# A change to a kernel

A Trainium2 kernel in raw Bass. Each change is traced through the code before it is run; then its result is given, and at the end why.

## The inputs

From the reference program:

~~~python
kernel_name = 'mk_audio_tower_d1_tok_audfeat768_r4_b19ad9'
~~~

The reference program's inputs, by name, type and shape:

~~~text
x: float32 [32, 125, 192]
L0_tok_w: float32 [192, 1]
L0_tok_b: float32 [1]
L0_attn_w_qkv: float32 [576, 192]
L0_attn_b_qkv: float32 [576]
L0_attn_w_proj: float32 [192, 192]
L0_attn_b_proj: float32 [192]
L0_attn_sw_qkv: float32 [576]
L0_attn_sw_proj: float32 [192]
L0_attn_s_a1: float32 [1]
L0_attn_s_attn: float32 [1]
L0_attn_s_a2: float32 [1]
L0_attn_s_a3: float32 [1]
L0_ffn_scale: float32 [192]
L0_ffn_gate_w: float32 [16, 192]
L0_ffn_gate_b: float32 [16]
L0_ffn_w1: float32 [16, 192, 384]
L0_ffn_b1: float32 [16, 384]
L0_ffn_w2: float32 [16, 192, 192]
L0_ffn_b2: float32 [16, 192]
~~~

## The kernel

This version passes the check below. Parts that the changes do not touch are left out, as marked.

~~~python
from contextlib import ExitStack
import numpy as np
import concourse.bass as bass
from concourse import mybir
ALU = mybir.AluOpType
ACT = mybir.ActivationFunctionType
AX = mybir.AxisListType.X
F32 = mybir.dt.float32
F16 = mybir.dt.float16
BF16 = mybir.dt.bfloat16
I8 = mybir.dt.int8
I16 = mybir.dt.int16
I32 = mybir.dt.int32
U16 = mybir.dt.uint16
B, N, C = 32, 125, 192
KEEP = 88
H, DH = 12, 16
E, FF = 16, 192
T = B * KEEP
TT = T // 128
NQ = B // 4
NT = 3 * NQ
MAIN = 96
TAIL = 32
HC = 3
CA, CB = 128, C - 128
XS = 16.0
WS = 64.0
# ... lines 29 to 34 left out
def audio_tower(nc, x, tok_w, tok_b, w_qkv, b_qkv, w_proj, b_proj, sw_qkv, sw_proj, s_a1, s_attn,
                s_a2, s_a3, ffn_scale, gate_w, gate_b, w1, b1, w2, b2, out):
    ctx = ExitStack()
    with ctx:
# ... lines 39 to 45 left out
        base_dram = nc.dram_tensor("base_rows", (T, C), F32, kind="Internal").ap()
        arena = sb("arena", [128, B * C], F32)
# ... lines 48 to 69 left out
        xsel = sb("xsel", [128, NT, C], F32)
        w1s = sb("w1s", [128, 4, E, 2 * FF], F16)
        w2s = sb("w2s", [128, 4, E, C], F16)
        tT = sb("tT", [128, 3, T], F16)
        tE = sb("tE", [128, T], F16)
# ... lines 75 to 84 left out
        S_ratio = sb("S_ratio", [128, H, KEEP], U16)
        S_rb = sb("S_rb", [128, H, KEEP], BF16)
        S_p = sb("S_p", [128, H, KEEP], I16)
# ... lines 88 to 95 left out
        WA = sb("WA", [128, 768 + C], F16)
        WD = sb("WD", [128, 768 + C], F16)
# ... lines 98 to 100 left out
        idh = sb("idh", [128, 128], F16)
# ... lines 102 to 112 left out
        one_row = sb("one_row", [128, 1], F32)
# ... lines 114 to 124 left out
        mv = sb("mv", [128, NT, 2], F32)
        mv2 = sb("mv2", [128, NT, 2], F32)
        rs = sb("rs", [128, 6, NT], F32)
        b2s = sb("b2s", [MAIN, C], F16)
        stage_in = [stage, tT[:, :, :].rearrange("p a b -> p (a b)").bitcast(F32)[:, 0:3072].rearrange("p (e x) -> p e x", e=2)]
        w_nat = tE[0:MAIN, :].bitcast(F32)[:, 0:6 * C].rearrange("p (j c) -> p j c", j=6)
# ... lines 131 to 133 left out
        w_wide = pTs[0:MAIN, :, :].rearrange("p a b -> p (a b)").bitcast(F16).rearrange("p (j c) -> p j c", j=6)
# ... lines 135 to 145 left out
        aw = [carve([2, 2 * FF], F16, 2) for _ in range(2)]
        aT = [carve([2, 384], F16, 2) for _ in range(2)]
# ... lines 148 to 152 left out
        tw = pTs[:, :, :].rearrange("p a b -> p (a b)")[:, 0:3 * 2 * C].bitcast(F16).rearrange("p (i c) -> p i c", i=3)
        used[0] = 0
        based = [carve([3, C], F32, 4) for _ in range(2)]
        flat = stage[:, :, :].rearrange("p a b -> p (a b)")
        offs = [0]
        def cut(width):
            offs[0] += TT * width
            return flat[:, offs[0] - TT * width:offs[0]].rearrange("p (t w) -> p t w", t=TT)
# ... lines 161 to 164 left out
        fwide = S_sq[:, :, :].rearrange("p a b -> p (a b)")[:, 0:TT * 48].bitcast(F16).rearrange("p (t r) -> p t r", t=TT)
        extra = sb("extra", [128, 3 * E + C], F32)
        stb = sb("stb", [128, NT, 6], F32)
        pS = pb("pS", [128, 4, 512], F32)
        pP = pb("pP", [128, 2, 1024], BF16)
        pO = pb("pO", [128, 512], F32)
        pX = pb("pX", [128, 512], F32)
        proj_ps = pP[:, 1, 512:896].bitcast(F32)
        s_all = pS[:, :, 0:HC * KEEP]
        u_all = S_u[:, :, :].rearrange("p (j c) m -> p j (c m)", j=4)
        xsel_ps = [pS[:, 2 * i:2 * i + 2, :].rearrange("p b (t c) -> p (b t) c", t=2)[:, 0:3, 0:C] for i in range(2)]
        bc_ps = [pO[:, 0:4 * N].rearrange("p (b n) -> p b n", b=4), pX[:, 0:4 * N].rearrange("p (b n) -> p b n", b=4)]
        wT_ps = [pP[:, i, :].bitcast(F16) for i in range(2)]
        wpT_ps = pS[:, 3, :].bitcast(BF16)[:, 0:HC * C].rearrange("p (c n) -> p c n", c=HC)
        xT_ps = pX[:, 0:C].bitcast(F16).rearrange("p (k n) -> p k n", k=3)
        v_ps = pX[0:MAIN, 0:2 * C].rearrange("p (b c) -> p b c", b=2)
        first_ps = [pX] + [pS[:, j, :] for j in range(4)] + [pO]
# ... lines 182 to 188 stand in the diff
        names = """tok_loaded small_loaded pads_zeroed nat_loaded nat8 nat_wide zeroed wt_ps wt_done consts
            iota_ready masks_ready
            scored score_ready diag_ready bcast tied ranked picked gathered evac_x stat_a stat_b var1 root1 rstd1
            norm1 high1 low1 pool_steps xT_tail xr_filled xr_drained qk_cast v_8 v_cast
# ... lines 193 to 199 stand in the diff
            h_ready g_done l_done gs_ready a_ready hi_ready lo_ready aT_filled aTs_ready mm2_done
            res_ready""".split()
        s = {n: sem(n) for n in names}
        x_loaded = [sem(f"x_loaded{i}") for i in range(4)]
        stage_loaded = [sem(f"stage_loaded{i}") for i in range(2)]
        base_loaded = [sem(f"base_loaded{i}") for i in range(2)]
        out_stored = [sem(f"out_stored{i}") for i in range(2)]
        base_saved = [sem(f"base_saved{i}") for i in range(2)]
# ... lines 208 to 213 left out
        def tile_slots(eng, slot):
# ... lines 215 to 219 left out
            for st in range(15, NT + 3):
                slot(st, st, st // 3)
        def pair_slots(eng, slot):
            for st in range(16):
                slot(st, st, 0)
            with eng.Fori(1, TT // 2) as i:
                for st in range(16):
                    slot(st + 16, i * 16 + st, i)
            for st in range(16, 19):
                slot(st + 16 * (TT // 2 - 1), 8 * TT + st - 16, TT // 2)
        block = ctx.enter_context(nc.Block())
        @block.sync
        def _(sp):
            def small(dst, src):
                sp.dma_start(dst, src, allow_slow_non_contiguous=True).then_inc(s["small_loaded"], 16)
            sp.dma_start(wtok[:, :], tok_w.rearrange("c o -> o c").partition_broadcast(N) if False else
                         tok_w.rearrange("c o -> (o c)").partition_broadcast(N)).then_inc(s["tok_loaded"], 16)
            for g in range(4):
                sp.dma_start(x_in[:, 8 * g:8 * g + 8, :],
# ... lines 239 to 241 left out
            sp.dma_start(w_nat, w_qkv.rearrange("(j p) c -> p j c", p=MAIN)).then_inc(s["nat_loaded"], 16)
            sp.dma_start(wp_nat, w_proj.rearrange("(j p) c -> p j c", p=MAIN)).then_inc(s["nat_loaded"], 16)
# ... lines 244 to 250 left out
            sp.wait_ge(s["pads_zeroed"], 2)
# ... lines 252 to 255 left out
            sp.wait_ge(s["extra_zero"], 1)
            gT = gate_w.rearrange("e c -> c e")
            for dst, src in ((extra[:, 0:E], gT[0:CA]), (extra[0:CB, E:2 * E], gT[CA:C]),
                             (extra[64:64 + CB, E:2 * E], gT[CA:C]),
# ... lines 260 to 263 left out
                sp.dma_start(dst, src, allow_slow_non_contiguous=True).then_inc(s["extra_loaded"], 16)
            def load_pair(r, e):
                st, two = stage_in[r], bass.ds(e, 2)
                loads = [(st[:, :, 0:384], w1[two, 0:CA, :]), (st[:, :, 768:960], w2[two, 0:CA, :])]
                for p in (0, 64):
                    loads += [(st[p:p + CB, :, 384:768], w1[two, CA:C, :]), (st[p:p + CB, :, 960:1152], w2[two, CA:C, :])]
                for dst, src in loads:
                    sp.dma_start(dst, src.rearrange("e k f -> k e f")).then_inc(stage_loaded[r], 16)
                for p in (64, 96):
                    sp.dma_start(st[p:p + 1, :, 1152:1536], b1[two, :].unsqueeze(0)).then_inc(stage_loaded[r], 16)
            sp.wait_ge(s["zeroed"], 7)
            for r in range(2):
                load_pair(r, 2 * r)
            with sp.Fori(1, E // 4) as i:
                for r in range(2):
                    sp.wait_ge(s["stage_low"], i * 20 + 10 * (r - 1))
                    load_pair(r, i * 4 + 2 * r)
            for q in range(NQ):
                r = q % 2
                sp.wait_ge(s["base_ready"], 3 * (q + 1))
                row = 4 * KEEP * q
                sp.dma_start(base_dram[row:row + 3 * KEEP].rearrange("(i p) c -> p i c", p=KEEP),
                             based[r][0:KEEP, :, :]).then_inc(base_saved[r], 16)
                row += 3 * KEEP
                sp.dma_start(base_dram[row:row + 64].rearrange("(i p) c -> p i c", p=TAIL),
# ... lines 289 to 296 stand in the diff
                sp.dma_start(base_in[r], base_dram[bass.ts(t, 128), :]).then_inc(base_loaded[r], 16)
            def store(r, t, count):
                sp.wait_ge(s["res_ready"], count)
                sp.dma_start(out_rows[bass.ts(t, 128), :], res[r]).then_inc(out_stored[r], 16)
            for r in range(2):
                sp.sem_inc(out_stored[r], 16)
                load_base(r, r)
            with sp.Fori(0, TT // 2 - 1) as i:
# ... lines 305 to 307 left out
            for r in range(2):
                store(r, TT - 2 + r, TT - 1 + r)
            for r in range(2):
                sp.wait_ge(out_stored[r], 16 * TT // 2 + 16)
        @block.gpsimd
        def _(pool):
# ... lines 314 to 316 left out
            for t in (idf, idh, idb):
# ... lines 318 to 321 left out
            for t in (idf, idh, idb):
# ... lines 323 to 328 left out
            for t in (WA, WD, stage[:, :, 1152:1536], stage_in[1][:, :, 1152:1536], vq[0], vq[1], wp_wide):
                pool.memset(t[tuple([slice(None)] * len(t.shape))], 0.0).then_inc(s["zeroed"], 1)
            def low_extra():
                pool.wait_ge(s["extra_high"], 4)
                for done, (dst, a, b) in enumerate(((gws[:, 1, :], extra[:, 0:E], gws[:, 0, :]),
                                                    (gws[0:CB, 3, :], extra[0:CB, E:2 * E], gws[0:CB, 2, :]),
# ... lines 335 to 338 left out
            def low_expert(m, e, r, half):
                st, done = stage_in[r][:, half, :], m * 10 + 5 * half
                pool.wait_ge(s["stage_high"], m * 3 + 3)
                for k_, (rows, kind, ws, at, width) in enumerate(((slice(0, 128), 0, w1s, 0, 384), (slice(0, CB), 2, w1s, 384, 384),
                                                                  (slice(96, 128), 3, w1s, 1152, 384), (slice(0, 128), 0, w2s, 768, C),
                                                                  (slice(0, CB), 2, w2s, 960, C))):
# ... lines 345 to 359 left out
            for g in range(NQ + 3):
                if g < NQ:
# ... lines 362 to 393 left out
            def slot(st, n, q):
                i, rn = st % 3, (st // 3 + 1) % 2
                if 2 <= st <= NT + 1:
# ... lines 397 to 401 left out
                if st == 22:
                    pool.wait_ge(s["nat8"], 8)
                    pool.wait_ge(s["oq_ready"], n - 1)
                    pool.memset(tE[64:128, :], 0.0).then_inc(s["te_ones"], 1)
                    for m, p in enumerate((64, 96)):
                        pool.wait_ge(s["te_ones"], m + 1)
                        pool.memset(tE[p:p + 1, :], XS).then_inc(s["te_ones"], 1)
                    pool.wait_ge(s["te_ones"], 3)
                if i == 0 and st < NT:
                    for half in range(2):
                        low_expert(q, q * 2 + half, st // 3 % 2, half)
                if st // 3 + 1 < NQ:
# ... lines 414 to 418 left out
                if i == 2 and st // 3 + 2 < NQ:
                    low_x(q + 2)
            tile_slots(pool, slot)
            for q in range(NQ):
                pool.wait_ge(s["scaled2"], q + 1)
                pool.wait_ge(s["high2"], q + 1)
                low_halves(pool, tw, ts_, s["low2"])
            pool.wait_ge(s["te_ones"], 3)
            pool.wait_ge(s["fw_high"], 2)
            pool.tensor_tensor(fwide[:, :, 32:32 + E], fw2[:, :, :], fwide[:, :, 0:E],
                               ALU.subtract).then_inc(s["fw_low"], 1)
        @block.scalar
        def _(act):
            act.wait_ge(s["zeroed"], 7)
            act.wait_ge(s["nat8"], 8)
            act.activation(w_wide[:, :, 0:C], w_i8, ACT.Copy).then_inc(s["nat_wide"], 1)
            act.activation(w_wide[:, :, C:256], w_i8[:, :, CA:C], ACT.Copy).then_inc(s["nat_wide"], 1)
            for j in range(2):
                act.activation(wp_wide[:, j, :, 0:DH], wp_i8[:, j, :].rearrange("p (h d) -> p h d", d=DH),
                               ACT.Copy).then_inc(s["nat_wide"], 1)
            act.wait_ge(s["wt_ps"], 3)
            for dst, src in ((WA, wT_ps[0]), (WD, wT_ps[1])):
                act.activation(dst[:, 0:768].rearrange("p (g d) -> p g d", d=32)[:, :, 0:DH],
                               src[:, 0:2 * C].rearrange("p (g d) -> p g d", d=DH), ACT.Copy).then_inc(s["wt_done"], 1)
                act.activation(dst[:, 768:768 + C], src[:, 2 * C:3 * C], ACT.Copy).then_inc(s["wt_done"], 1)
            act.activation(WpT[:, :, :], wpT_ps, ACT.Copy).then_inc(s["wt_done"], 1)
            def high_extra():
                act.wait_ge(s["extra_scaled"], 1)
                for dst, src in ((gws[:, 0, :], extra[:, 0:E]), (gws[:, 2, :], extra[:, E:2 * E]),
                                 (gws[64:128, 3, :], extra[64:128, 2 * E:3 * E]), (b2s[:, :], extra[0:MAIN, 3 * E:])):
                    act.activation(dst, src, ACT.Copy).then_inc(s["extra_high"], 1)
            def high_bias(m, e, r):
                act.wait_ge(s["bias_scaled"], m + 1)
                act.activation(w1s[64:128, 3, bass.ds(e, 2), :], stage_in[r][64:128, :, 1152:1536],
                               ACT.Copy).then_inc(s["stage_high"], 1)
                act.wait_ge(s["stage_scaled"], m + 1)
                act.activation(w2s[:, 0:4:2, bass.ds(e, 2), :].rearrange("p k e f -> p e k f"),
                               stage_in[r][:, :, 768:1152].rearrange("p e (k f) -> p e k f", k=2),
                               ACT.Copy).then_inc(s["stage_high"], 1)
            def high_w1(e, r):
                act.activation(w1s[:, 0:4:2, bass.ds(e, 2), :].rearrange("p k e f -> p e k f"),
                               stage_in[r][:, :, 0:768].rearrange("p e (k f) -> p e k f", k=2),
                               ACT.Copy).then_inc(s["stage_high"], 1)
            for q in range(NQ):
                act.wait_ge(s["gathered"], q + 1)
# ... lines 464 to 481 stand in the diff
                act.wait_ge(s["norm1"], 3 * q + 3)
                act.activation(xw[:, :, 0:C], xn[:, :, :], ACT.Copy).then_inc(s["high1"], 1)
            def quant_qk(q, c, bank=pX):
                act.wait_ge(s["xr_filled"], 11 * q + (4 + c))
                if c == 0:
                    act.wait_ge(s["qk_cast"], 6 * q)
                act.activation(qk8[:, c, :], bank[:, 0:384], ACT.Identity, scale=qkA[:, c:c + 1],
                               bias=qkB[:, c:c + 1]).then_inc(s["xr_drained"], 1)
            def quant_scores(n):
                act.wait_ge(s["scores_ready"], n + 1)
                act.activation(u_all, s_all, ACT.Identity, scale=k(K_UQ)).then_inc(s["u_ready"], 1)
            act.wait_ge(s["consts"], 1)
            high_x(0)
            for c in range(6):
                quant_qk(0, c, first_ps[c])
            high_x(1)
            quant_scores(0)
            def slot(st, n, q):
                i, nxt = st % 3, st // 3 + 1 < NQ
                if st < NT:
                    act.wait_ge(s["w_ready"], n + 1)
                    act.wait_ge(s["pow_ready"], n)
# ... lines 504 to 529 stand in the diff
                        act.wait_ge(s["o_ready"], n - 1)
                    act.activation(pTs[0:KEEP, 0:8, :].rearrange("p h n -> p (h n)"), pP[0:KEEP, 0, :],
                                   ACT.Copy).then_inc(s["pTs_ready"], 1)
                    act.wait_ge(s["pT_ready"], 2 * n)
# ... lines 534 to 550 stand in the diff
            tile_slots(act, slot)
            act.wait_ge(s["var2"], 1)
# ... lines 553 to 563 stand in the diff
            act.wait_ge(s["fw_zero"], 1)
            for col in (0, 64):
                act.activation(fwide[:, :, col:col + E], fw2[:, :, :], ACT.Copy).then_inc(s["fw_high"], 1)
            for g in range(3):
                act.wait_ge(s["fwT_filled"], g + 1)
                m = min(8, TT - 8 * g)
                act.activation(fwT[:, 1024 * g:1024 * g + 128 * m], fwT_psum[g][:, 0:128 * m],
                               ACT.Copy).then_inc(s["fwT_ready"], 1)
            def pair(st, p, it):
                r = st % 2
                if 1 <= st <= 8 * TT:
# ... lines 575 to 577 left out
                    act.activation(aw[1 - r][:, :, 0:FF], act_f, ACT.Copy).then_inc(s["hi_ready"], 1)
                if st < 8 * TT:
# ... lines 580 to 583 left out
                if 2 <= st <= 8 * TT + 1:
# ... lines 585 to 587 left out
                    act.activation(aT[r], aT_ps[r], ACT.Copy).then_inc(s["aTs_ready"], 1)
            pair_slots(act, pair)
        @block.vector
        def _(dve):
            chain = [0]
            def link(ins):
                chain[0] += 1
                ins.then_inc(s["dve_chain"], 1)
                dve.wait_ge(s["dve_chain"], chain[0])
            dve.wait_ge(s["tok_loaded"], 16)
            for b in range(B):
# ... lines 599 to 602 left out
                dve.tensor_tensor_reduce(junk[b % 10], x_in[:, b, :], wtok[:, :], 1.0, 0.0, ALU.mult, ALU.add,
# ... lines 604 to 606 left out
            dve.tensor_scalar(scoreb[:, :], score[:, :], sc[0:N, 0:1], None, ALU.add).then_inc(s["score_ready"], 1)
# ... lines 608 to 614 left out
            def constants():
# ... lines 616 to 626 left out
                link(dve.tensor_tensor(k(K_X), kf[:, 13:14], kf[:, 16:17], ALU.add))
                link(dve.reciprocal(k(K_IX), k(K_X)))
                link(dve.tensor_scalar(k(K_GB), k(K_IX), -0.5, 0.5, ALU.mult, ALU.add))
# ... lines 630 to 638 left out
                link(dve.memset(one_row[:, :], 0.0))
                for p in (64, 96):
                    link(dve.memset(one_row[p:p + 1, :], 1.0))
                link(dve.tensor_scalar(one_ws[:, :], one_row[:, :], WS, None, ALU.mult))
# ... lines 643 to 649 left out
                dve.tensor_scalar(extra[:, :], extra[:, :], WS, None, ALU.mult).then_inc(s["extra_scaled"], 1)
                dve.memset(kf[:, 20:21], 0.0).then_inc(s["consts"], 1)
            def stats_x(q):
                dve.wait_ge(s["evac_x"], q + 1)
                for i in range(3):
# ... lines 655 to 657 left out
                    dve.bn_stats(st6[:, i, :], xsel[:, n, :]).then_inc(s["stat_a"], 1)
# ... lines 659 to 663 left out
            for g in range(NQ):
# ... lines 665 to 671 left out
                for j in range(4):
                    b = 4 * g + j
                    dve.wait_ge(s["tied"], b + 1)
                    dve.scalar_tensor_tensor(junk[5 + b % 5][:, 0:N], bc_ps[g % 2][0:N, j, :], scoreb[:, b:b + 1],
                                             junk[b % 5][:, 0:N], ALU.is_gt, ALU.add,
# ... lines 677 to 681 left out
            for q in range(NQ - 4, NQ):
                stats_x(q)
            dve.wait_ge(s["stat_b"], NT)
            dve.tensor_scalar(rs[:, 0, :], mv[:, :, 1], LN_EPS, None, ALU.add).then_inc(s["var1"], 1)
            dve.wait_ge(s["root1"], 1)
            link(dve.reciprocal(rs[:, 2, :], rs[:, 1, :]))
            link(dve.tensor_scalar(rs[:, 3, :], rs[:, 2, :], XS, None, ALU.mult))
            def norm_x(q):
                for i in range(3):
                    if i == 0:
                        dve.wait_ge(s["low1"], 2 * q)
                    dve.tensor_scalar(xn[:, i, :], xsel[:, 3 * q + i, :], mv[:, 3 * q + i, 0:1],
                                      rs[:, 3, bass.ds(3 * q + i, 1)], ALU.subtract, ALU.mult).then_inc(s["norm1"], 1)
# ... lines 695 to 703 left out
            def quant_v(q, h, first):
# ... lines 705 to 707 left out
                dve.tensor_tensor(v8[0:MAIN, 2 * h:2 * h + 2, :], vacc[0:MAIN],
                                  vB[0:MAIN, :].unsqueeze(1).broadcast_to([MAIN, 2, C]), ALU.add).then_inc(s["v_8"], 1)
            dve.wait_ge(s["gathered"], NQ)
# ... lines 711 to 717 left out
            def slot(st, n, q):
                i, nxt = st % 3, st // 3 + 1 < NQ
                m = n - 3
                if st < NT:
# ... lines 722 to 727 left out
                    dve.scalar_tensor_tensor(S_w[:, :, :], S_u[:, :, :], k(K_C),
                                             negmx[:, :].unsqueeze(2).broadcast_to([128, H, KEEP]), ALU.add,
                                             ALU.add).then_inc(s["w_ready"], 1)
                if st >= 3:
                    dve.wait_ge(s["proj_ready"], n - 2)
# ... lines 733 to 738 stand in the diff
                    dve.wait_ge(s["y_ready"], n)
                    dve.wait_ge(s["sum1_ready"], n)
                    if st >= 2:
                        dve.wait_ge(s["rb_ready"], n - 1)
                    dve.tensor_tensor(S_ratio[:, :, :], S_sq[:, :, :], esum1[:, :].unsqueeze(2).broadcast_to([128, H, KEEP]),
# ... lines 744 to 753 left out
                if nxt and i == 0:
                    evac_xT(q + 1, 1)
                if st >= 3:
                    dve.wait_ge(s["pr_a"], n - 2)
                    dve.tensor_tensor(pr8[:, :], pr[:, :], pB[:, :], ALU.add).then_inc(s["pr_b"], 1)
                if st < NT:
                    dve.wait_ge(s["g_ready"], n + 1)
                    dve.wait_ge(s["sq_ready"], n)
                    dve.scalar_tensor_tensor(S_rho[:, :, :], S_g[:, :, :], k(K_X), S_w[:, :, :], ALU.mult,
                                             ALU.subtract).then_inc(s["rho_ready"], 1)
                    dve.wait_ge(s["e_ready"], n)
# ... lines 765 to 778 stand in the diff
                if st >= 3:
                    dve.wait_ge(s["pr_b"], n - 2)
                    dve.scalar_tensor_tensor(xsel[:, m, :], pr8[:, :], sc[:, 4:5], xsel[:, m, :], ALU.mult,
                                             ALU.add).then_inc(s["resid"], 1)
                if nxt and i == 2:
                    quant_v(q + 1, 1, False)
                if i == 2 and st // 3 + 2 < NQ:
                    norm_x(q + 2)
                if st >= 3:
                    dve.wait_ge(s["resid"], n - 2)
                    dve.bn_stats(stb[:, m, :], xsel[:, m, :]).then_inc(s["stats2"], 1)
                if st < NT:
# ... lines 791 to 794 left out
                    dve.scalar_tensor_tensor(S_e[:, :, :], S_sq[:, :, :], k(K_KK), S_pow[:, :, :].bitcast(BF16), ALU.add,
# ... lines 796 to 798 left out
                    dve.tensor_reduce(esum[:, :], S_e[:, :, :], AX, ALU.add).then_inc(s["sum_ready"], 1)
# ... lines 800 to 803 left out
            dve.wait_ge(s["stats2"], NT)
            for n in range(NT):
                ins = dve.bn_aggr(mv2[:, n, :], stb[:, n, :])
            link(ins)
            mean, var = mv2[:, :, 0], mv2[:, :, 1]
            dve.tensor_scalar(rs[:, 0, :], var, LN_EPS, None, ALU.add).then_inc(s["var2"], 1)
            dve.wait_ge(s["root2"], 1)
            link(dve.reciprocal(rs[:, 2, :], rs[:, 1, :]))
            link(dve.tensor_tensor(rs[:, 3, :], var, rs[:, 2, :], ALU.mult))
            link(dve.tensor_tensor(rs[:, 3, :], rs[:, 3, :], rs[:, 2, :], ALU.mult))
            dve.tensor_scalar(rs[:, 3, :], rs[:, 3, :], LN_EPS, None, ALU.add).then_inc(s["ssq2"], 1)
            dve.wait_ge(s["root2"], 2)
# ... lines 816 to 822 stand in the diff
                    n = 3 * q + i
                    dve.wait_ge(s["tT_filled"], n + 1)
                    at = 4 * KEEP * q + KEEP * i
                    dve.tensor_copy(tT[:, :, at:at + KEEP], tT_ps[n % 2][:, :, 0:KEEP]).then_inc(s["tT_drained"], 1)
                    at = 4 * KEEP * q + 3 * KEEP + TAIL * i
# ... lines 828 to 840 stand in the diff
                    n = 3 * q + i
                    dve.tensor_scalar(tn[:, i, :], xsel[:, n, :], mv2[:, n, 0:1], rs[:, 5, n:n + 1], ALU.subtract,
                                      ALU.mult).then_inc(s["norm2"], 1)
                dve.wait_ge(s["norm2"], 3 * q + 3)
                if q:
                    dve.wait_ge(s["low2"], 2 * q)
                    dve.wait_ge(s["high2"], q)
                dve.tensor_tensor(ts_[:, :, :], tn[:, :, :], fsc[:, :].unsqueeze(1).broadcast_to([128, 3, C]),
                                  ALU.mult).then_inc(s["scaled2"], 1)
                if q:
                    evac_tT(q - 1)
            evac_tT(NQ - 1)
            dve.wait_ge(s["scaled2"], NQ)
            dve.wait_ge(s["norm2"], NT)
            dve.wait_ge(s["stage_low"], 5 * E)
            dve.memset(fwide[:, :, :], 0.0).then_inc(s["fw_zero"], 1)
            link(dve.memset(gates[:, :, E:], NEG))
            dve.wait_ge(s["gate_filled"], 1)
            dve.tensor_scalar(gates[:, :, 0:E], gate_psum, 1.0 / (XS * WS), None, ALU.mult).then_inc(s["gates_ready"], 1)
            dve.wait_ge(s["gates_ready"], 1)
            for t in range(TT):
                ins = dve.max(best[:, t, :], gates[:, t, 0:E])
            ins.then_inc(s["best_ready"], 1)
# ... lines 864 to 867 left out
            for t in range(TT):
                ins = dve.match_replace(out=marked[:, t, :], in_to_replace=keep4[:, t, :], in_values=gates[:, t, :],
                                        imm_value=POS)
            ins.then_inc(s["marked_ready"], 1)
            dve.tensor_tensor(fw[:, :, :], gates[:, :, 0:E], best[:, :, 0:1].broadcast_to([128, TT, E]),
# ... lines 873 to 877 left out
            link(dve.tensor_reduce(fsum[:, :], fw[:, :, :], AX, ALU.add))
            link(dve.reciprocal(frec[:, :], fsum[:, :]))
            link(dve.tensor_tensor(fwq[:, :, :], fw[:, :, :], frec[:, :].unsqueeze(2).broadcast_to([128, TT, E]), ALU.mult))
            dve.tensor_scalar(fw2[:, :, :], fwq[:, :, :], 256.0, None, ALU.mult).then_inc(s["fw_ready"], 1)
            link(dve.tensor_scalar(fwq[:, :, :], fwq[:, :, :], 0.25, None, ALU.mult))
            def finish_tile(tpar, t, iters):
# ... lines 884 to 886 left out
                dve.scalar_tensor_tensor(res[tpar], sum_ps[tpar], 2.0 ** -14, base_in[tpar], ALU.mult,
                                         ALU.add).then_inc(s["res_ready"], 1)
            def pair(st, p, it):
                r = st % 2
                if 1 <= st <= 8 * TT:
# ... lines 892 to 901 left out
                if st < 8 * TT:
                    dve.wait_ge(s["h_ready"], p + 1)
                    dve.wait_ge(s["gs_ready"], p)
                    dve.tensor_scalar(glu, hid_ps[r][:, :, 0:FF], 1.0 / (XS * WS), 7.0, ALU.mult,
                                      ALU.min).then_inc(s["g_done"], 1)
                if 1 <= st <= 8 * TT:
# ... lines 908 to 910 left out
                if st < 8 * TT:
                    if st >= 2:
                        dve.wait_ge(s["a_ready"], 2 * p - 2)
                    dve.tensor_scalar(lin[r], hid_ps[r][:, :, FF:2 * FF], -6.0 * XS * WS, 8.0 * XS * WS, ALU.max,
                                      ALU.min).then_inc(s["l_done"], 1)
                if st == 12:
                    finish_tile(0, 0, 0)
                elif st % 16 == 4 and 16 < st < 8 * TT:
# ... lines 919 to 925 stand in the diff
        def _(pe):
            pe.wait_ge(s["masks_ready"], 5)
            def gather(g):
                pe.wait_ge(s["picked"], 4 * g + 4)
                if g >= 2:
                    pe.wait_ge(s["evac_x"], g - 1)
                for i in range(3):
                    pe.matmul(xsel_ps[g % 2][0:MAIN, i, :], pick[g % 2][:, i, :], x_in[:, 4 * g + i, :],
                              start=True, stop=True)
                    ins = pe.matmul(xsel_ps[g % 2][MAIN:128, i, :], pick[g % 2][:, 3, TAIL * i:TAIL * i + TAIL],
                                    x_in[:, 4 * g + 3, :], start=True, stop=True)
                ins.then_inc(s["gathered"], 1)
            for g in range(NQ):
# ... lines 939 to 941 left out
                pe.matmul((pO, pX)[g % 2][:, 0:4 * N],
                          ones[0:N, :], diag[g % 4].rearrange("p b n -> p (b n)"),
                          start=True, stop=True).then_inc(s["bcast"], 1)
                if g == 1:
                    pe.wait_ge(s["nat_wide"], 4)
                    for kind in range(2):
                        for j in range(6):
                            ins = pe.transpose(wT_ps[kind][:, MAIN * j:MAIN * j + MAIN],
                                               w_wide[:, j, 128 * kind:128 * kind + 128], idh[0:MAIN, 0:MAIN])
                        ins.then_inc(s["wt_ps"], 1)
                    for c in range(HC):
                        for j in range(2):
                            ins = pe.transpose(wpT_ps[:, c, MAIN * j:MAIN * j + MAIN],
                                               wp_wide[:, j, 4 * c:4 * c + 4, :].rearrange("p h d -> p (h d)"), idb[0:MAIN, 0:MAIN])
                    ins.then_inc(s["wt_ps"], 1)
# ... lines 957 to 960 left out
            for g in range(NQ - 3, NQ):
                gather(g)
            pe.wait_ge(s["evac_x"], NQ)
            pe.wait_ge(s["ranked"], B)
            def transpose_x(q, i):
                pe.wait_ge(s["xr_drained"], 11 * q + i)
                src = xw[:, i, :]
                pe.transpose(xT_ps[:, 0, :], src[:, 0:CA], idh[:, :])
                pe.transpose(xT_ps[:, 1, :], src[:, 256:384], idh[:, :])
                pe.transpose(xT_ps[:, 2, :], src[:, CA:CA + 128], idh[:, :]).then_inc(s["xr_filled"], 1)
            def project_qk(q, c, bank=pX):
                pe.wait_ge(s["xr_drained"], 11 * q + (3 + c) if bank is pX else 3)
                pe.wait_ge(s["xT_tail"], 3 * q + 3)
                for kind, W in enumerate((WA, WA, WD)):
                    ins = pe.matmul(bank[:, 0:384], W[:, 128 * c:128 * c + 128], xT[:, kind, :],
                                    start=kind == 0, stop=kind == 2)
                ins.then_inc(s["xr_filled"], 1)
            def project_v(q, h, bank=v_ps):
                pe.wait_ge(s["xr_drained"], 11 * q + (9 + h) if bank is v_ps else 9)
                for b in range(2):
                    i = 2 * h + b
                    for kind, W in enumerate((WA, WA, WD)):
                        ins = pe.matmul(bank[:, b, :], xT[:, kind, MAIN * i:MAIN * i + MAIN], W[:, 768:768 + C], start=kind == 0, stop=kind == 2)
                ins.then_inc(s["xr_filled"], 1)
            def scores(n, Q, i, r):
                pe.wait_ge(s["qk_cast"], 6 * Q + 6)
                pe.wait_ge(s["u_ready"], n)
                for c in range(HC):
                    for rows, at, m, b in ((slice(0, MAIN), MAIN * i, MAIN, i),
                                           (slice(MAIN, 128), 3 * MAIN + TAIL * i, TAIL, 3)):
                        for j in range(4):
                            blk = slice(32 * j, 32 * j + 32)
                            ins = pe.matmul(pS[rows, j, KEEP * c:KEEP * c + KEEP], qT[r][blk, c, at:at + m],
                                            kT[r][blk, c, MAIN * b:MAIN * b + KEEP], start=True, stop=True)
                ins.then_inc(s["scores_ready"], 1)
# ... lines 996 to 998 left out
            for c in range(6):
                project_qk(0, c, first_ps[c])
            pe.wait_ge(s["xr_drained"], 9)
            project_v(0, 0, v_first[0])
            project_v(0, 1, v_first[1])
            pe.wait_ge(s["xr_drained"], 11)
            scores(0, 0, 0, 0)
# ... lines 1006 to 1012 stand in the diff
                    Q = q if (st + 1) % 3 else q + 1
                    scores(n + 1, Q, (st + 1) % 3, ((st + 1) // 3) % 2)
                if nxt and i == 0:
                    pe.wait_ge(s["low1"], 2 * (q + 1) + 2)
# ... lines 1017 to 1024 stand in the diff
                        pe.wait_ge(s["pTs_ready"], 2 * n - 2)
                    for h in range(8):
                        ins = pe.transpose(pP[0:KEEP, 0, 128 * h:128 * h + 128], S_p[:, h, :].bitcast(BF16), idb[:, :])
                    ins.then_inc(s["pT_ready"], 1)
                    if st >= 3:
                        pe.wait_ge(s["pr_a"], n - 2)
                    for h in range(8, 12):
                        ins = pe.transpose(pP[0:KEEP, 1, 128 * (h - 8):128 * (h - 8) + 128], S_p[:, h, :].bitcast(BF16),
                                           idb[:, :])
                    ins.then_inc(s["pT_ready"], 1)
# ... lines 1035 to 1041 stand in the diff
                    pe.wait_ge(s["oq_ready"], n - 1)
                    if st >= 3:
                        pe.wait_ge(s["pr_a"], n - 2)
                    pe.wait_ge(s["pTs_ready"], 2 * n if st <= NT else 2 * NT)
                    for c in range(HC):
                        ins = pe.matmul(proj_ps, oq[:, 128 * c:128 * c + 128], WpT[:, c, :],
                                        start=c == 0, stop=c == HC - 1)
                    ins.then_inc(s["proj_ready"], 1)
                if 1 <= st <= NT:
# ... lines 1051 to 1055 left out
                        pe.wait_ge(s["o8_ready"], n - 1)
                    for c in range(HC):
                        for j in range(4):
                            for b, lo, hi in ((ip, 0, MAIN), (3, MAIN, 128)):
                                ins = pe.matmul(pO[32 * j:32 * j + 32, 128 * c + lo:128 * c + hi],
# ... lines 1061 to 1069 stand in the diff
            for q in range(NQ):
                pe.wait_ge(s["low2"], 2 * q + 2)
                for i in range(3):
                    n = 3 * q + i
                    if n >= 2:
                        pe.wait_ge(s["tT_drained"], 2 * (n - 1))
                    src, dst = tw[:, i, :], tT_ps[n % 2]
# ... lines 1077 to 1083 stand in the diff
            for t in range(TT):
                cols = slice(128 * t, 128 * t + 128)
                for n, (lhs, kind) in enumerate(((tT[:, 0, cols], 0), (tT[:, 0, cols], 1), (tT[:, 1, cols], 0),
# ... lines 1087 to 1098 stand in the diff
                if st < 8 * TT:
                    t = it * 2 + (st % 16) // 8
                    if st >= 2:
                        pe.wait_ge(s["l_done"], p - 1)
                        pe.wait_ge(s["g_done"], p - 1)
                    for e in range(2):
                        ee = 2 * (st % 8) + e
                        for n, (lhs, kind) in enumerate(((tT[:, 0, bass.ts(t, 128)], 0), (tT[:, 0, bass.ts(t, 128)], 1),
                                                         (tT[:, 1, bass.ts(t, 128)], 0), (tT[:, 2, bass.ts(t, 128)], 2),
# ... lines 1108 to 1113 stand in the diff
                    if st >= 4:
                        pe.wait_ge(s["aTs_ready"], p - 3)
                    for e in range(2):
                        src = aw[r][:, e, :]
                        dst = aT_ps[r][:, e, :].rearrange("p (k n) -> p k n", k=3)
                        pe.transpose(dst[:, 0, :], src[:, 0:CA], idh[:, :])
                        pe.transpose(dst[:, 1, :], src[:, 256:384], idh[:, :])
                        ins = pe.transpose(dst[:, 2, :], src[:, CA:CA + 128], idh[:, :])
                    ins.then_inc(s["aT_filled"], 1)
                if st >= 3:
# ... lines 1124 to 1130 left out
                    for e in range(2):
# ... lines 1132 to 1134 left out
                        for n, (lhs, kind, rows) in enumerate(((0, 0, 128), (0, 1, 128), (1, 0, 128), (2, 2, 128),
                                                               (2, 3, CB))):
                            ins = pe.matmul(sum_ps[tpar], src[0:rows, lhs, :], w2s[0:rows, kind, ee, :], start=False,
                                            stop=last and n == 4)
                    ins.then_inc(s["mm2_done"], 1)
# ... lines 1140 to 1143 left out
_OUTS = [((B, KEEP, C), 'float32')]
# ... lines 1145 to 1162 left out
~~~

## The check

Each version is built for the chip and then run in the instruction-level simulator with its race detector on. The run must end, and the outputs must be finite and agree with the reference within bounds. A version can fail by a data race, a semaphore race, a deadlock, NaN or inf, wrong values, a read of memory that it has not written, or a refusal by the build. The simulator fills memory that was never written with NaN and refuses most reads of bytes that still belong to an earlier tile. The race detector takes semaphore waits and drains, with what follows from them, as order. Queue order serves between TensorE's matmuls and transposes, except in the row-tile case below; on another engine it does not order a compute instruction's write after an earlier compute instruction's read, whatever the distance. It also counts as data races, when nothing orders them, two engines on one PSUM bank and 32-partition quadrant, reads included; two matmuls from different row tiles of one tiling mode into one bank and quadrant; and two Pool instructions in which different Q7 cores both read or both write the same 16 partitions, the cores being counted from each operand's start partition. A wait on an engine's compute instruction covers its earlier compute instructions. Most reads of SBUF or PSUM bytes last written under another tensor's name are refused, padding included.

## Change 1, to the kernel above

~~~diff
--- before.py
+++ after.py
@@ -182,7 +182,7 @@
         v_first = [bank[0:MAIN, 0:2 * C].rearrange("p (b c) -> p b c", b=2) for bank in (pX, pS[:, 0, :])]
         tT_ps = [b[:, 0:C].bitcast(F16).rearrange("p (k n) -> p k n", k=3) for b in (pX, pO)]
         gate_psum = pP[:, 0, :].bitcast(F32)[:, 0:TT * E].rearrange("p (t e) -> p t e", t=TT)
-        fwT_psum = [pS[:, i, :].bitcast(F16)[0:MAIN, :] for i in range(3)]
+        fwT_psum = [b[0:MAIN, :].bitcast(F16) for b in (pX, pO, pX)]
         hid_ps = [pS[:, 0:2, 0:2 * FF], pS[:, 2:4, 0:2 * FF]]
         aT_ps = [b[:, 0:384].bitcast(F16).rearrange("p (e n) -> p e n", e=2) for b in (pX, pO)]
         sum_ps = [pP[:, i, :].bitcast(F32)[:, 0:C] for i in range(2)]
@@ -193,7 +193,7 @@
             scores_ready u_ready max_ready w_ready g_ready rho_ready pow_ready sq_ready e_ready
             sum_ready sum1_ready ln_ready y_ready ratio_ready rb_ready p_ready pT_ready pTs_ready o_ready
             o8_ready oq_ready proj_ready pr_a pr_b resid stats2
-            dve_chain root2 var2 ssq2 base_ready base_saved norm2 scaled2 high2 low2 tT_filled tT_drained te_copied
+            dve_chain root2 var2 ssq2 base_ready base_saved norm2 scaled2 high2 low2 tT_filled tT_drained te_copied coeffs
             te_ones stage_scaled bias_scaled stage_high stage_low extra_loaded extra_scaled extra_high extra_low extra_zero
             gate_filled gates_ready best_ready keep_ready marked_ready gsub gexp fw_ready fw_zero fw_high fw_low
             fwT_filled fwT_ready
@@ -289,8 +289,6 @@
                              based[r][MAIN:128, 0:2, :]).then_inc(base_saved[r], 16)
                 sp.dma_start(base_dram[row + 64:row + KEEP],
                              based[r][MAIN:MAIN + KEEP - 64, 2, :]).then_inc(base_saved[r], 16)
-            sp.wait_ge(s["tT_drained"], 2 * NT)
-            sp.dma_start(tE[0:CB, :], tT[0:CB, 2, :]).then_inc(s["te_copied"], 16)
             for r in range(2):
                 sp.wait_ge(base_saved[r], 48 * NQ // 2)
             def load_base(r, t):
@@ -464,18 +462,17 @@
                 act.activation(xsel[:, 3 * q:3 * q + 3, :], xsel_ps[q % 2], ACT.Copy).then_inc(s["evac_x"], 1)
                 if q == 0:
                     high_extra()
-                if q in (1, 4):
-                    m = q // 3
-                    st = stage_in[m]
+                if q == 1:
+                    st = stage_in[0]
                     act.wait_ge(s["consts"], 1)
-                    act.wait_ge(stage_loaded[m], 128)
+                    act.wait_ge(stage_loaded[0], 128)
                     act.activation(st[64:128, :, 1152:1344], st[64:128, :, 1152:1344], ACT.Copy, scale=WS)
                     act.activation(st[64:128, :, 1344:1536], st[64:128, :, 1344:1536], ACT.Identity, scale=WS,
                                    bias=one_ws[64:128, :]).then_inc(s["bias_scaled"], 1)
                     act.activation(st[:, :, 0:1152], st[:, :, 0:1152], ACT.Copy, scale=WS).then_inc(s["stage_scaled"], 1)
-                if q in (2, 5):
-                    high_bias(q // 3, 2 * (q // 3), q // 3)
-                    high_w1(2 * (q // 3), q // 3)
+                if q == 2:
+                    high_bias(0, 0, 0)
+                    high_w1(0, 0)
             act.wait_ge(s["var1"], 1)
             act.activation(rs[:, 1, :], rs[:, 0, :], ACT.Sqrt).then_inc(s["root1"], 1)
             def high_x(q):
@@ -504,26 +501,27 @@
                     act.activation(S_g[:, :, :], S_w[:, :, :], ACT.Identity, scale=k(K_IX),
                                    bias=k(K_GB)).then_inc(s["g_ready"], 1)
                 if nxt and i == 1:
-                    quant_qk(q + 1, 0)
+                    quant_qk(q + 1, 1)
                 if st < NT - 1:
                     quant_scores(n + 1)
-                if nxt and i == 1:
-                    quant_qk(q + 1, 1)
                 if 2 <= st <= NT + 1:
                     act.wait_ge(s["o_ready"], n - 1)
                     if st >= 3:
                         act.wait_ge(s["oq_ready"], n - 2)
                     act.activation(o8[:, :], pO[:, 0:384], ACT.Identity, scale=k(K_CO)).then_inc(s["o8_ready"], 1)
-                late, r = i == 0 and 3 <= st <= 18, (st // 3 + 1) % 2
-                if late:
-                    high_bias(q + 1, q * 2 + 2, r)
+                if nxt and i == 1:
+                    quant_qk(q + 1, 2)
+                if i == 2 and st <= 20:
+                    high_bias(q + 1, q * 2 + 2, (st // 3 + 1) % 2)
+                if i == 0 and 3 <= st < NT:
+                    high_w1(q * 2, st // 3 % 2)
                 if st < NT:
                     act.wait_ge(s["rho_ready"], n + 1)
                     if st >= 1:
                         act.wait_ge(s["ratio_ready"], n)
                     act.activation(S_sq[:, :, :], S_rho[:, :, :], ACT.Square, bias=k(K_NB2)).then_inc(s["sq_ready"], 1)
                 if nxt and i == 1:
-                    quant_qk(q + 1, 2)
+                    quant_qk(q + 1, 3)
                 if 1 <= st <= NT:
                     act.wait_ge(s["pT_ready"], 2 * n - 1)
                     if st >= 2:
@@ -534,17 +532,14 @@
                     act.activation(pTs[0:KEEP, 8:12, :].rearrange("p h n -> p (h n)"), pP[0:KEEP, 1, 0:512],
                                    ACT.Copy).then_inc(s["pTs_ready"], 1)
                 if nxt and i == 1:
-                    quant_qk(q + 1, 3)
                     quant_qk(q + 1, 4)
                 if i == 2 and st // 3 + 2 < NQ:
                     high_x(q + 2)
-                if late:
-                    high_w1(q * 2 + 2, r)
                 if st < NT:
                     act.wait_ge(s["e_ready"], n + 1)
                     act.activation(S_sq[:, :, :], S_e[:, :, :], ACT.Ln, bias=k(K_TINY)).then_inc(s["ln_ready"], 1)
-                if nxt and i == 1:
-                    quant_qk(q + 1, 5)
+                if nxt and i < 2:
+                    quant_qk(q + 1, 5 * i)
                 if st < NT:
                     act.wait_ge(s["ln_ready"], n + 1)
                     act.activation(S_sq[:, :, :], S_sq[:, :, :], ACT.Exp, scale=-1.0).then_inc(s["y_ready"], 1)
@@ -553,11 +548,30 @@
             act.activation(rs[:, 1, :], rs[:, 0, :], ACT.Sqrt).then_inc(s["root2"], 1)
             act.wait_ge(s["ssq2"], 1)
             act.activation(rs[:, 4, :], rs[:, 3, :], ACT.Sqrt).then_inc(s["root2"], 1)
+            def base_rows(q):
+                r = q % 2
+                act.wait_ge(s["coeffs"], 1)
+                if q >= 2:
+                    act.wait_ge(base_saved[r], 48 * (q // 2))
+                for i in range(3):
+                    n = 3 * q + i
+                    act.activation(based[r][:, i, :], xsel[:, n, :], ACT.Identity, scale=rs[:, 1, n:n + 1],
+                                   bias=rs[:, 0, n:n + 1]).then_inc(s["base_ready"], 1)
+            def last_rows(q):
+                act.wait_ge(s["tT_drained"], 6 * q + 6)
+                act.activation(tE[0:CB, 4 * KEEP * q:4 * KEEP * (q + 1)], tT[0:CB, 2, 4 * KEEP * q:4 * KEEP * (q + 1)],
+                               ACT.Copy).then_inc(s["te_copied"], 1)
             for q in range(NQ):
                 act.wait_ge(s["scaled2"], q + 1)
                 if q:
                     act.wait_ge(s["tT_filled"], 3 * q)
                 act.activation(tw[:, :, 0:C], ts_[:, :, :], ACT.Copy).then_inc(s["high2"], 1)
+                if q >= 2:
+                    base_rows(q - 2)
+                    last_rows(q - 2)
+            for q in range(NQ - 2, NQ):
+                base_rows(q)
+                last_rows(q)
             act.wait_ge(s["gsub"], 1)
             act.activation(fw2[:, :, :], fw[:, :, :], ACT.Exp).then_inc(s["gexp"], 1)
             act.wait_ge(s["fw_ready"], 1)
@@ -733,6 +747,14 @@
                     dve.tensor_tensor(pr[:, :], proj_ps, pA[:, :], ALU.mult).then_inc(s["pr_a"], 1)
                 if nxt and i == 0:
                     evac_xT(q + 1, 0)
+                if i == 1 and st <= 19:
+                    r = (st // 3 + 1) % 2
+                    stg = stage_in[r]
+                    dve.wait_ge(stage_loaded[r], q * 64 + 64 * (3 - r))
+                    dve.tensor_scalar(stg[64:128, :, 1152:1344], stg[64:128, :, 1152:1344], WS, None, ALU.mult)
+                    dve.tensor_scalar(stg[64:128, :, 1344:1536], stg[64:128, :, 1344:1536], one_row[64:128, :], WS,
+                                      ALU.add, ALU.mult).then_inc(s["bias_scaled"], 1)
+                    dve.tensor_scalar(stg[:, :, 0:1152], stg[:, :, 0:1152], WS, None, ALU.mult).then_inc(s["stage_scaled"], 1)
                 if nxt and i == 2:
                     scale_v(q + 1, 0)
                 if 1 <= st <= NT:
@@ -765,14 +787,6 @@
                     dve.tensor_scalar(S_pow[:, :, :], S_g[:, :, :], 127.0, 128.0, ALU.add, ALU.mult).then_inc(s["pow_ready"], 1)
                 if nxt and i == 0:
                     evac_xT(q + 1, 2)
-                if i == 0 and 3 <= st <= 18:
-                    r = (st // 3 + 1) % 2
-                    stg = stage_in[r]
-                    dve.wait_ge(stage_loaded[r], q * 64 + 64 * (3 - r))
-                    dve.tensor_scalar(stg[64:128, :, 1152:1344], stg[64:128, :, 1152:1344], WS, None, ALU.mult)
-                    dve.tensor_scalar(stg[64:128, :, 1344:1536], stg[64:128, :, 1344:1536], one_row[64:128, :], WS,
-                                      ALU.add, ALU.mult).then_inc(s["bias_scaled"], 1)
-                    dve.tensor_scalar(stg[:, :, 0:1152], stg[:, :, 0:1152], WS, None, ALU.mult).then_inc(s["stage_scaled"], 1)
                 if nxt and i == 2:
                     quant_v(q + 1, 0, False)
                     scale_v(q + 1, 1)
@@ -816,7 +830,7 @@
             link(dve.reciprocal(rs[:, 5, :], rs[:, 4, :]))
             link(dve.scalar_tensor_tensor(rs[:, 5, :], rs[:, 5, :], XS, rs[:, 2, :], ALU.mult, ALU.mult))
             link(dve.scalar_tensor_tensor(rs[:, 0, :], mean, -1.0, rs[:, 2, :], ALU.mult, ALU.mult))
-            link(dve.tensor_scalar(rs[:, 1, :], rs[:, 2, :], 1.0, None, ALU.add))
+            dve.tensor_scalar(rs[:, 1, :], rs[:, 2, :], 1.0, None, ALU.add).then_inc(s["coeffs"], 1)
             dve.wait_ge(s["stage_low"], 5 * E)
             def evac_tT(q):
                 for i in range(3):
@@ -828,13 +842,6 @@
                     m = min(TAIL, KEEP - TAIL * i)
                     dve.tensor_copy(tT[:, :, at:at + m], tT_ps[n % 2][:, :, MAIN:MAIN + m]).then_inc(s["tT_drained"], 1)
             for q in range(NQ):
-                r = q % 2
-                if q >= 2:
-                    dve.wait_ge(base_saved[r], 48 * (q // 2))
-                for i in range(3):
-                    n = 3 * q + i
-                    dve.tensor_scalar(based[r][:, i, :], xsel[:, n, :], rs[:, 1, n:n + 1], rs[:, 0, n:n + 1], ALU.mult,
-                                      ALU.add).then_inc(s["base_ready"], 1)
                 if q:
                     dve.wait_ge(s["scaled2"], q)
                 for i in range(3):
@@ -919,7 +926,8 @@
                     finish_tile(1, it * 2 - 1, it - 1)
                 elif st % 16 == 12 and st < 8 * TT:
                     finish_tile(0, it * 2, it)
-            dve.wait_ge(s["fwT_ready"], 3)
+            for r in range(2):
+                dve.wait_ge(base_saved[r], 48 * NQ // 2)
             pair_slots(dve, pair)
             finish_tile(1, TT - 1, TT // 2 - 1)
         @block.tensor
@@ -1006,7 +1014,7 @@
             def slot(st, n, q):
                 i, nxt = st % 3, st // 3 + 1 < NQ
                 if nxt and i == 1:
-                    project_qk(q + 1, 0)
+                    project_qk(q + 1, 1)
                 if nxt and i == 2:
                     project_v(q + 1, 0)
                 if st < NT - 1:
@@ -1017,8 +1025,8 @@
                     transpose_x(q + 1, 0)
                     transpose_x(q + 1, 1)
                 if nxt and i == 1:
-                    project_qk(q + 1, 1)
                     project_qk(q + 1, 2)
+                    project_qk(q + 1, 3)
                 if 1 <= st <= NT:
                     pe.wait_ge(s["p_ready"], n)
                     if st >= 2:
@@ -1035,7 +1043,7 @@
                 if nxt and i == 0:
                     transpose_x(q + 1, 2)
                 if nxt and i == 1:
-                    project_qk(q + 1, 3)
+                    project_qk(q + 1, 4)
                 if nxt and i == 2:
                     project_v(q + 1, 1)
                 if 2 <= st <= NT + 1:
@@ -1061,9 +1069,8 @@
                                                 vq[rp][0:KEEP, b, 4 * c + j, :], pTs[0:KEEP, 3 * j + c, lo:hi],
                                                 start=True, stop=True)
                     ins.then_inc(s["o_ready"], 1)
-                if nxt and i == 1:
-                    project_qk(q + 1, 4)
-                    project_qk(q + 1, 5)
+                if nxt and i < 2:
+                    project_qk(q + 1, 5 * i)
             tile_slots(pe, slot)
             pe.wait_ge(s["o8_ready"], NT)
             pe.wait_ge(s["xr_drained"], 11 * NQ)
@@ -1077,7 +1084,7 @@
                     pe.transpose(dst[:, 0, :], src[:, 0:CA], idh[:, :])
                     pe.transpose(dst[:, 1, :], src[:, 256:384], idh[:, :])
                     pe.transpose(dst[:, 2, :], src[:, CA:CA + 128], idh[:, :]).then_inc(s["tT_filled"], 1)
-            pe.wait_ge(s["te_copied"], 16)
+            pe.wait_ge(s["te_copied"], NQ)
             pe.wait_ge(s["te_ones"], 3)
             pe.wait_ge(s["extra_low"], 4)
             pe.wait_ge(s["pr_a"], NT)
@@ -1087,12 +1094,15 @@
                                                  (tT[:, 2, cols], 2), (tE[:, cols], 3))):
                     ins = pe.matmul(gate_psum[:, t, :], lhs, gws[:, kind, :], start=n == 0, stop=n == 4)
             ins.then_inc(s["gate_filled"], 1)
-            pe.wait_ge(s["fw_low"], 1)
-            for t in range(TT):
-                ins = pe.transpose(fwT_psum[t // 8][:, 128 * (t % 8):128 * (t % 8) + 128], fwide[:, t, :], idh[:, :])
-                if t % 8 == 7 or t == TT - 1:
-                    ins.then_inc(s["fwT_filled"], 1)
-            pe.wait_ge(s["fwT_ready"], 3)
+            def transpose_weights():
+                pe.wait_ge(s["fw_low"], 1)
+                for t in range(TT):
+                    if t == 16:
+                        pe.wait_ge(s["fwT_ready"], 1)
+                    ins = pe.transpose(fwT_psum[t // 8][:, 128 * (t % 8):128 * (t % 8) + 128], fwide[:, t, :], idh[:, :])
+                    if t % 8 == 7 or t == TT - 1:
+                        ins.then_inc(s["fwT_filled"], 1)
+                pe.wait_ge(s["fwT_ready"], 3)
             pe.wait_ge(s["stage_low"], 5 * E)
             def pair(st, p, it):
                 r = st % 2
@@ -1108,6 +1118,8 @@
                                                          (tE[:, bass.ts(t, 128)], 3))):
                             ins = pe.matmul(hid_ps[r][:, e, :], lhs, w1s[:, kind, ee, :], start=n == 0, stop=n == 4)
                     ins.then_inc(s["h_ready"], 1)
+                if st == 2:
+                    transpose_weights()
                 if 2 <= st <= 8 * TT + 1:
                     pe.wait_ge(s["hi_ready"], p - 1)
                     pe.wait_ge(s["lo_ready"], 2 * p - 2)
~~~

### Trace

1. The hunks, in order.
 - `fwT_psum` moves from pS banks 0-2 to (pX, pO, pX).
 - Semaphore `coeffs` is added.
 - sync drops the `tT_drained` wait and the tE DMA.
 - scalar, prelude: staging is kept for m=0 only.
 - scalar, slots: `quant_qk` c=0 moves to the end of slot i=0, c=1..5 are spread over i=1, `high_bias` goes to i=2 and `high_w1` to the next i=0.
 - scalar, tail: `base_rows` (based) and `last_rows` (tE rows 0-63).
 - vector: stage scaling moves to i=1, `st <= 19`; `rs[:, 1]` signals `coeffs`; the based writes go; the `fwT_ready` wait becomes two `base_saved` waits.
 - tensor: `project_qk` is reordered, `te_copied` is awaited at NQ, and the weight transposes move into pair st=2.

2. Stage scaling counts. Vector runs at st=1,4,...,19, so q=0..6 and m=q+1=1..7. `load_pair` issues 8 DMAs, 128 per load. The wait `q * 64 + 64 * (3 - r)` gives m=1: 128 on buffer 1; m=2: 64+192=256 on buffer 0; m=4: 192+192=384; m=7: 384+128=512. Each is the full count of load m//2+1. m=0 stays with the scalar prelude, so `bias_scaled` and `stage_scaled` reach m+1 in order. Could vector's m=1 increment meet scalar's wait for m=0? Vector's slot 1 comes after its slot 0 wait for `g_ready` 1, which scalar issues after the whole prelude. That closes it.

3. `stage_high`. m=0 gives 3 in the prelude. m=1: `high_bias(1, 2, 1)` at st=2 gives 5, `high_w1(2, 1)` at st=3 gives 6. Pool at st=3 waits `m * 3 + 3` = 6. Middle m=4: bias at st=11 with r=0, w1 at st=12 with e=8, r=0, count 15. Last m=7: bias at st=20, w1 at st=21, count 24. `high_w1` has no wait of its own, but scalar already waited `stage_scaled` m+1 inside `high_bias`. Could pool's wait at st=3 close a cycle? Scalar reaches `high_w1` after `o_ready` n-1 and `oq_ready` n-2, both from earlier slots of tensor and pool. No cycle. The reload by sync waits `stage_low`: m=3 needs 20, given by `low_expert` at pool slot 3, and vector wants m=3 at st=7. Closed.

4. `project_qk` and `quant_qk`. `xr_filled` must run 3 transposes, then c=0..5, then v. Tensor's new order is c=0 at the end of i=0, then 1, 2, 3, 4, 5 in i=1; scalar has the same order, and `5 * i` is 0 and 5. At st=0, tensor's c=0 waits `xr_drained` 14 and `xT_tail` 6. Vector's `evac_xT(1, 2)` stands before its `e_ready`; scalar waits `e_ready` before `quant_qk(1, 0)`. Tensor's other waits in that slot need scalar work that stands earlier. The line that raises `xT_tail` is left out; its placement cannot be read.

5. Slot i=1, does it lock? Tensor: c=1, scores, c=2 (needs c=1 drained, before `quant_scores`), c=3 (needs c=2 drained). Scalar drains c=2 after o8, which needs `o_ready` n-1 from tensor's previous slot. Scalar's c=3 stands after Square, which needs `rho_ready`. Vector's printed waits before it on tensor are `proj_ready` n-2 and nothing of this slot. Then the pT transposes run, pTs is copied, c=4 needs c=3 drained, c=5 needs c=4. Scalar takes c=4 after both pTs copies and c=5 before Exp. No cycle in the printed lines.

6. A cast of c=0 could now run earlier: does it overwrite qT/kT in use? The buffer for q+1 last served group q-1, whose last scores, tile 3q-1, tensor issued in slot 3q-2. `project_qk(q+1, 0)` comes later on tensor and its completion precedes `xr_drained`. The qk8 side has `qk_cast` 6(q+1) at c=0. Closed.

7. `base_rows`. rs row 0 is linked before the row 1 write, and `coeffs` on the row 1 write covers both. Nothing printed writes those rows afterwards. xsel is final, since `coeffs` comes after `stats2` NT on vector. At q=2 scalar waits `base_saved[0]` 48, and only q=0's three DMAs can have raised it because q=2's save needs `base_ready` 9. At q=7 it waits 144. Finals are 48*4=192. Identity with [128,1] scale and bias computes the same affine form as the removed vector line.

8. `last_rows`. At loop q, scalar waits `tT_drained` 6(q-1). Vector finishes `evac_tT(q-2)` in iteration q-1, before `scaled2` q+1, already awaited. Final: 42 then 48; `evac_tT(7)` needs `tT_filled` 24, which needs `low2` 16 and `high2` 8, issued before. Columns 352q to 352q+352 end at 2816 = T. The evacuations of a group cover 3*88 and 32+32+24 columns, 352 in all. `te_copied` reaches 8 = NQ. Rows 64-127 stay with pool. The older w_nat bytes in tE were consumed before `nat8` 8, which scalar awaited. Closed.

9. Transposes at pair st=2. TT=22, so groups of 8, 8, 6; 1024 F16 values are 2 KiB, one bank. pX and pO last held tT_ps, drained by 48, which `te_copied` 8 implies. Group 2 returns to pX after `fwT_ready` 1. aT_ps[0] is pX, first written at st=2 after `fwT_ready` 3. hid_ps uses pS from st=0; scalar's last read of pS precedes `o8_ready` NT, which tensor awaited. sum_ps starts at st=3, after `fw_low`, which follows vector's gate read.

10. Could st=2 lock? Tensor needs `l_done` 1 and `g_done` 1. Vector's slot 0 gives both: `gs_ready` 0 holds at once and the `a_ready` wait ahead of `l_done` is only for `st >= 2`. Scalar waits `fwT_filled` before its pairs, but nothing tensor needs up to the end of the weight transposes in st=2 comes from scalar's pairs. Pool's `fw_low` stands before its end. No cycle.

11. Vector now starts pairs before the transposes finish. Does glu or lin[0] overlap fwide in S_sq or fwT? fwide is a view of S_sq. `based` is carved from the same arena as `aw` and `aT`; vector waits 192 on both `base_saved`, and scalar's aw writes follow vector's pair results. Closed for these.

12. sync no longer waits `tT_drained` 48 before `load_base`. The load follows both `base_saved` 192, hence scalar's `base_rows(7)` and `scaled2` 8. Pool's low2 for q=7 and tensor's last reads of tw may still run; tw is in pTs. Where base_in and ts_ lie is left out, so no fault can be shown. The same holds for fwT against a based row still being saved. The Trainium skill page "DMA: Bandwidth & Descriptors" says completion is not FIFO per issuing engine, so only the `base_saved` counts serve as order here, and they are awaited in full.

13. Weighing. All counts, banks and queues in printed lines agree. The riskiest new access is the fwT transposes into pX and pO among the pairs, closed by `pe.wait_ge(s["fwT_ready"], 3)` before the first aT transpose. What remains is a data race through an overlay whose definition is left out, at base_in, fwT or glu, and less so a deadlock over `xT_tail`. The forecast is a pass.

Verdict before the run: it passes the check (chance of passing: 74 in 100).

### Result

The version passed the check.

## Why change 1 passed

A near version failed with a data race:

~~~text
RaceCondition: Single-core race (core 0)
WRITE(arena) without proper synchronization with prior op READ(arena) that updates base_saved0 to 160, but this WRITE only waited on base_saved0 >= 144. The prior op is SDMA packets on HWDGE queue of SP (qSPDynamicHW) engines 0,1,2,3,4,5,6,7,8,9,10 (#117 on engine 0).
Prior Instruction I-204 :  SP DMACopy wait:S[base_ready]>=21 out=[dt.float32@base_rows_set+405504:[[192, 88], [16896, 3], [1, 192]]] in=[dt.float32@arena_set:[[6144, 88], [192, 3], [1, 192]]] queue=qSPDynamicHW mode=Copy oob_is_err=True cce_op=AluOpType.bypass single_packet=False ant_dge_precooked=True  update:S[base_saved0]+=16
[cut]
~~~

From that version to this one:

~~~diff
--- before.py
+++ after.py
@@ -927,4 +927,6 @@
                 elif st % 16 == 12 and st < 8 * TT:
                     finish_tile(0, it * 2, it)
+            for r in range(2):
+                dve.wait_ge(base_saved[r], 48 * NQ // 2)
             pair_slots(dve, pair)
             finish_tile(1, TT - 1, TT // 2 - 1)
~~~

`based` is carved after `used[0] = 0`, so it shares arena space with earlier carvings, `glu` and `lin` among them. Vector used to fill `based`; now scalar does, and sync still saves it by DMA. The riskiest point is vector's pair work writing arena while the last saves still read it.

Vector's two waits on `48 * NQ // 2` = 192 before `pair_slots(dve, pair)` keep it right: 4 groups per buffer, 3 DMAs of 16 each. The near version lacks exactly these lines. Its message names I-204, which waits `base_ready` >= 21 = 3*(6+1). It is group 6's first save from `based[0]`, and it takes `base_saved0` from 144 to 160. The arena write had only 144 behind it, the count scalar awaits in `base_rows(6)`. The message does not name that write; it is likely vector's first pair write.

Before the change, the likely guard was the tE DMA, queued on sync after the saves. Its 64 partitions use 16 engines, and tensor awaited `te_copied` 16 before the gate matmuls. By the Trainium skill's DMA page, each engine's increment lands only after that engine's earlier writes, which covers the engines 0 to 10 used by I-204. The change removes that DMA. The deciding rule, from the check, the message and that page, is that an engine's write must follow the full count of the sync DMA reading those bytes, or of a later DMA on its queue whose increments cover its engines.

The trace in hindsight. The forecast was right. Step 11 decided it: "vector waits 192 on both `base_saved`". Step 13 ranked the transposes into pX and pO as riskiest, while the near run broke at the saves that step 11 closed. Steps 4, 8, 11 and 12 leaned on left-out lines for `xT_tail`, the consumption of `w_nat`, and the places of glu, lin, fwT and `base_in`. The pass settles those doubts for the simulator; nothing was run on a chip.

To carry over. When a change removes a DMA or wait that stood behind earlier DMAs on its queue, or moves a buffer's writer to another engine, check that every engine which later overwrites the shared bytes still has the full count of every DMA reading them, or of a later DMA on the same queue that covers their engines.
